# A change to a kernel

A Trainium2 kernel in raw Bass. Each change is traced through the code before it is run; then its result is given, and at the end why.

## The inputs

From the reference program:

~~~python
kernel_name = 'mk_decoder_postln_d2_seqx_r4_19e76b'
~~~

The reference program's inputs, by name, type and shape:

~~~text
x: float32 [4, 512, 512]
fside_BxS2xS2_0: float32 [4, 512, 512]
ctx_1024: float32 [4, 512, 256]
L0_attn_in_proj_w: float32 [2048, 512]
L0_attn_conv_w: float32 [1024, 4]
L0_attn_conv_b: float32 [1024]
L0_attn_x_proj_w: float32 [160, 1024]
L0_attn_dt_proj_w: float32 [1024, 128]
L0_attn_dt_proj_b: float32 [1024]
L0_attn_A_log: float32 [1024, 16]
L0_attn_D: float32 [1024]
L0_attn_out_proj_w: float32 [512, 1024]
L0_ffn_w_gate: float32 [2048, 512]
L0_ffn_w_up: float32 [2048, 512]
L0_ffn_w_down: float32 [512, 2048]
L1_attn_mu_x: float32 [512]
L1_attn_Wx1: float32 [512, 160]
L1_attn_Wx2: float32 [5, 32, 512]
L1_attn_Wr: float32 [512, 256]
L1_attn_Ww1: float32 [512, 64]
L1_attn_Ww2: float32 [64, 256]
L1_attn_bw: float32 [256]
L1_attn_Wk: float32 [512, 256]
L1_attn_Wv: float32 [512, 512]
L1_attn_Wg: float32 [512, 512]
L1_attn_bonus: float32 [32, 8]
L1_attn_gn_w: float32 [16]
L1_attn_gn_b: float32 [16]
L1_attn_Wo: float32 [512, 512]
L1_xattn_in_proj_w: float32 [512, 256]
L1_xattn_conv_w: float32 [512, 1, 4]
L1_xattn_conv_b: float32 [512]
L1_xattn_x_proj_w: float32 [48, 512]
L1_xattn_dt_proj_w: float32 [512, 16]
L1_xattn_dt_proj_b: float32 [512]
L1_xattn_A_log: float32 [512, 16]
L1_xattn_D: float32 [512]
L1_ffn_Wr: float32 [512, 8]
L1_ffn_Wg: float32 [8, 512, 352]
L1_ffn_Wu: float32 [8, 512, 352]
L1_ffn_Wd: float32 [8, 352, 512]
L1_ffn_Sg: float32 [512, 1408]
L1_ffn_Su: float32 [512, 1408]
L1_ffn_Sd: float32 [1408, 512]
L1_ffn_Wsg: float32 [512, 1]
~~~

## The kernel

This version passes the check below. Parts that the changes do not touch are left out, as marked.

~~~python
from contextlib import ExitStack, contextmanager
import concourse.bass as bass
from concourse import mybir
F32 = mybir.dt.float32
BF16 = mybir.dt.bfloat16
ALU = mybir.AluOpType
ACT = mybir.ActivationFunctionType
AX = mybir.AxisListType
P = 128
T = 512
KM = 4
B = 4
NST = 16
GRP = 4
SLOT = 1536
RING = 4
EPS_LN = 1e-5
EPS_Q = 1e-6
QMAX = 127.0
ROUND = 12582912.0
J0, KI0, TR0 = 8, 4, 128
J1, KI1, TR1 = 4, 2, 16
FFN_TILES = 16
# ... lines 24 to 32 stand in the diff
W_MOE = W_PREP0 + 8
NSLOTS = W_MOE + MOE_TILES
PARAMS = {}
_at = 0
for _name, _n in (("cw0", 4 * J0), ("cb0", J0), ("dtb0", J0), ("d0", J0), ("alog0", NST * J0),
                  ("cw1", 4 * J1), ("cb1", J1), ("dtb1", J1), ("d1", J1), ("alog1", NST * J1),
# ... lines 39 to 56 left out
class WeightStream:
    def __init__(self, source, ring, landed, used, first, skip=None):
        self.source, self.ring, self.landed, self.used = source, ring, landed, used
        self.first = first
# ... lines 61 to 70 left out
    def load_until(self, sp, slot, ahead, last):
        while self.issued < min(self.number(slot) + ahead, self.number(last)):
            n = self.issued
            if n >= RING:
                sp.wait_ge(self.used, n - RING + 1)
            source = self.first + n
            if self.skip and source >= self.skip[0]:
                source += self.skip[1] - self.skip[0]
            sp.dma_start(self.ring[:, n % RING, :, :], self.source[source]).then_inc(self.landed[n % RING], 16)
            self.issued += 1
    def wait(self, pe, slot):
        n = self.number(slot)
        pe.wait_ge(self.landed[n % RING], 16 * (n // RING + 1))
        return self.ring[:, n % RING, :, :]
    def done(self, slots=1):
        self.owed += slots
    def tell(self, product):
# ... lines 88 to 93 left out
        self.source, self.split, self.whole, self.parts, self.slots = source, split, whole, parts, slots
    def begin(self, sems):
        self.landed, self.stored = sems[0:RING], sems[RING:2 * RING]
# ... lines 97 to 126 left out
def high(x):
    flat = x.bitcast(BF16)
    if len(x.shape) == 3:
        return flat.rearrange("p k (t two) -> p k t two", two=2)[:, :, :, 1]
    return flat.rearrange("p (t two) -> p t two", two=2)[:, :, 1]
def low(engine, out, x):
    return engine.tensor_tensor(out, x, high(x), ALU.subtract)
def halves(region):
    return region.bitcast(BF16)
def product(k, pe, out, w, at, m, x_hi, x_lo, start, stop, rows=P, tell=False):
    rows = rows if isinstance(rows, slice) else slice(0, rows)
    w_hi, w_lo = w[rows, 0, at:at + m], w[rows, 1, at:at + m]
    mm = pe.matmul(out, w_hi, x_hi, start=start, stop=False)
    if tell:
        k.w.tell(mm)
    pe.matmul(out, w_hi, x_lo, start=False, stop=False)
# ... lines 143 to 226 stand in the diff
                else:
                    pe.wait_ge(gdone, j - 3 - J)
# ... lines 229 to 279 stand in the diff
            pool.tensor_copy(rest_hi, rest[0]).then_inc(parted, 1)
            n = 1
            for rows, depth in ((slice(32, 64), 1), (slice(64, 96), 2)):
                for i in range(depth):
                    pool.wait_ge(parted, n)
                    pool.tensor_tensor(rest[1 - i][rows, :], rest[i][rows, :], rest_hi[rows, :], ALU.subtract).then_inc(parted, 1)
                    pool.wait_ge(parted, n + 1)
                    pool.tensor_copy(rest_hi[rows, :], rest[1 - i][rows, :]).then_inc(parted, 1)
# ... lines 288 to 338 stand in the diff
        y, dt, dtx, aneg = (k.y0, k.dt0, k.dtx0, k.a0) if which == 0 else (k.y1, k.dt1, k.dtx1, k.a1)
    groups = 0 if J is None else (NST // GRP) * J
    with ExitStack() as ctx:
        def sem(name):
            return k.sem(f"{tag}_{name}")
        if splitter:
            splitter.begin([sem(n) for n in splitter.SEMAPHORES])
# ... lines 346 to 348 left out
        gate_mm, up_mm, th, silu, hid, weighted, down = [sem(n) for n in ("gate_mm", "up_mm", "th", "silu", "hid", "weighted", "down")]
        hidlo, xsplit = sem("hidlo"), sem("xsplit")
        bc_mm, bc_in, decay, inp, scanned, read, half, summed = [
            sem(n) for n in ("bc_mm", "bc_in", "decay", "inp", "scanned", "read", "half", "summed")]
        blk = ctx.enter_context(nc.Block())
        t2, h2 = k.hid_t, k.hid_h
        bc = k.bc[:, :].rearrange("p (b s n t) -> p b s n t", b=2, s=2, n=GRP)
        xlo, hlo = (k.moe_xlo, k.moe_hlo) if gated else (k.ffn_xlo, k.ffn_hlo)
        def gate_slot(jt):
# ... lines 358 to 362 left out
        def _(sp):
            stream_block(k, sp, slot + tiles, last)
            if splitter:
                splitter.move(sp)
        @blk.tensor
        def _(pe):
            def broadcast(i):
                ng, r = divmod(i, 2 * GRP)
                row = (r // GRP) * NST + ng * GRP + r % GRP
# ... lines 372 to 375 left out
            def gate(jt):
                wt = k.w.wait(pe, slot + jt)
                if jt >= 2:
                    pe.wait_ge(silu, jt - 1)
                for c in range(KM):
                    mm = product(k, pe, gate_slot(jt), wt, c * P, P, high(k.xr[:, c, :]), xlo[:, c, :], c == 0, c == KM - 1)
                mm.then_inc(gate_mm, 1)
            def up(jt):
                wt = k.w.wait(pe, slot + jt)
                if jt >= 1:
                    pe.wait_ge(hid, jt)
                for c in range(KM):
                    mm = product(k, pe, up_bank, wt, (KM + c) * P, P, high(k.xr[:, c, :]), xlo[:, c, :], c == 0, c == KM - 1,
                                 tell=(c == 0))
                mm.then_inc(up_mm, 1)
            def down_proj(jt):
                wt = k.w.wait(pe, slot + jt)
# ... lines 393 to 419 left out
        def _(act):
# ... lines 421 to 434 left out
            rows = [] if J is None else list(range(2 * NST))
# ... lines 436 to 515 left out
        def _(pool):
            def inputs(s):
# ... lines 518 to 522 left out
                pool.tensor_tensor(h4, bc[:, ng % 2, 0, :, :], dtx[:, j, None, :].broadcast_to([P, GRP, T]), ALU.mult).then_inc(inp, 1)
            def add_output(s):
                for i in range(2):
                    pool.wait_ge(half, s + 1)
                    if s or i:
                        pool.wait_ge(summed, 2 * s + i)
                    pool.tensor_tensor(y[:, s % J, :], y[:, s % J, :], k.hh[s % 2][:, i * T:(i + 1) * T], ALU.add).then_inc(summed, 1)
            if groups:
                inputs(0)
            for step in range(max(tiles, groups)):
                if step + 1 < groups:
                    inputs(step + 1)
                for n in split_now(step):
                    if splitter.by_pool(n):
# ... lines 537 to 552 stand in the diff
                sp.wait_ge(stored, 16)
        @blk.tensor
        def _(pe):
            for c in range(KM):
                pe.wait_ge(res, c + 1)
                mm = pe.matmul(k.ps[:, 4, :] if not k.parts_high else k.ps[:, 0, :], k.meanmat[:], k.xc[:, c, :],
                               start=(c == 0), stop=(c == KM - 1))
                if c == 0:
                    k.w.tell(mm)
            mm.then_inc(mean, 1)
            for c in range(KM):
                pe.wait_ge(sq, c + 1)
                mm = pe.matmul(k.ps[:, 5, :] if not k.parts_high else k.ps[:, 1, :], k.meanmat[:], k.xr[:, c, :],
                               start=(c == 0), stop=(c == KM - 1))
            mm.then_inc(var, 1)
# ... lines 568 to 570 left out
        def _(act):
            for c in range(KM):
                act.wait_ge(cent, c + 1)
                act.activation(k.xr[:, c, :], k.xc[:, c, :], ACT.Square).then_inc(sq, 1)
            act.wait_ge(sq, KM)
            act.activation(k.warm, k.eps, ACT.Ln).then_inc(warm, 1)
            act.wait_ge(var, 1)
            act.activation(k.row[:], var_bank, ACT.Ln, bias=k.eps[:, 0:1]).then_inc(ln, 1)
            act.wait_ge(ln, 1)
            act.activation(k.row[:], k.row[:], ACT.Exp, scale=-0.5).then_inc(rs, 1)
        @blk.vector
        def _(dve):
            for c in range(KM):
                dve.tensor_tensor(k.xc[:, c, :], parts[c], k.xr[:, c, :], ALU.add).then_inc(res, 1)
            dve.wait_ge(mean, 1)
            for c in range(KM):
                dve.tensor_tensor(k.xc[:, c, :], k.xc[:, c, :], mean_bank, ALU.subtract).then_inc(cent, 1)
# ... lines 588 to 630 stand in the diff
        n = kt * P
        xs = R[:, 0:2048].rearrange("p (k t) -> p k t", t=T)[:, 0:kt, :]
        ws = R[:, 2048:4096].rearrange("p (k t) -> p k t", t=T)[:, 0:kt, :]
        q1 = R[:, 4096:8192].rearrange("p (c f) -> p c f", c=8)[:, :, 0:n]
        qb = R[:, 8192:10240].bitcast(BF16).rearrange("p (c f) -> p c f", c=8)[:, :, 0:n]
        qT = R[:, 10240:12288].bitcast(BF16).rearrange("p (s k t) -> p s k t", s=2, t=T)
        sm = R[:, 12288:12416]
        H = R[:, 12800:14848].rearrange("p (c t) -> p c t", t=T)
        A = k.xc[:, :, :]
        psb = k.ps[:, :, :].bitcast(BF16)
        def col(i, m=None):
# ... lines 642 to 650 stand in the diff
            step = [0]
            def chain(ins):
                step[0] += 1
# ... lines 654 to 661 stand in the diff
            chain(dve.tensor_scalar(col(1), col(1), EPS_Q, None, ALU.max))
            chain(dve.reciprocal(col(2), col(1)))
            dve.tensor_tensor(col(3), col(0), col(2), ALU.mult).then_inc(amax, 1)
            dve.wait_ge(sact, 2)
            chain(dve.tensor_scalar(col(4), col(3), EPS_Q, None, ALU.max))
            chain(dve.reciprocal(col(5), col(4)))
            for c in range(kt):
                dve.tensor_scalar(xs[:, c, :], xt[:, c, :], col(5)[:, c:c + 1], None, ALU.mult).then_inc(smooth, 1)
            for c in range(kt):
                dve.tensor_scalar(ws[:, c, :], wt[:, c, :], col(4)[:, c:c + 1], None, ALU.mult).then_inc(smooth, 1)
            for c in range(8):
                dve.wait_ge(turned, c + 1)
                dve.tensor_reduce(col(6, 8)[:, c:c + 1], k.ps[:, c, 0:n], AX.X, ALU.max, apply_absolute_value=True).then_inc(rmax, 1)
            dve.wait_ge(rmax, 8)
            chain(dve.tensor_scalar(col(7, 8), col(6, 8), EPS_Q, 1.0 / QMAX, ALU.max, ALU.mult))
            sc_ins = dve.reciprocal(col(8, 8), col(7, 8))
            sc_ins.then_inc(sc, 1)
            dve.wait_ge(sc, 1)
# ... lines 680 to 686 left out
            for oc in range(4):
                dve.wait_ge(mm_done, oc + 1)
                dst = H[:, oc, :] if hidden else A[:, oc, :]
# ... lines 690 to 738 left out
def mix_inputs(nc, k, slot, last):
    with ExitStack() as ctx:
        dl, mixed, msplit, zmm, zdone, zsplit = [k.sem(f"mixin_{n}") for n in ("delta", "mixed", "msplit", "zmm", "zdone", "zsplit")]
        blk = ctx.enter_context(nc.Block())
        @blk.sync
        def _(sp):
            stream_block(k, sp, slot + 1, last)
# ... lines 746 to 760 left out
        def _(pe):
            wt = k.w.wait(pe, slot)
# ... lines 763 to 771 left out
        def _(act):
            for i, rows in ((0, P), (1, 32)):
                act.wait_ge(zmm, i + 1)
                act.activation(k.z[0:rows, i, :], k.ps[0:rows, i, :], ACT.Tanh).then_inc(zdone, 1)
def mix_projections(nc, k, slot, last):
    with ExitStack() as ctx:
        mus, mult, added, msplit, outp, taken, lowr, lsplit, gth, gdone = [
            k.sem(f"mixp_{n}") for n in ("mus", "mult", "added", "msplit", "outp", "taken", "lowr", "lsplit", "gth", "gdone")]
        blk = ctx.enter_context(nc.Block())
        FIRST = {0: 0, 1: 2, 2: 5, 3: 7, 4: 11}
        @blk.sync
        def _(sp):
            stream_block(k, sp, slot + 7, last)
        @blk.tensor
        def _(pe):
# ... lines 787 to 791 left out
            def mixes(i):
                wt = k.w.wait(pe, slots[i])
                q = 32 * (i % 4)
                for f in range(KM):
                    if i >= 1:
                        pe.wait_ge(mult, (i - 1) * KM + f + 1)
                    product(k, pe, k.ps[:, f, :], wt, f * P, P, high(k.zrow(i)), k.zrow_lo(i), True, True,
                            rows=slice(q, q + 32)).then_inc(mus, 1)
# ... lines 800 to 851 left out
        def _(pool):
            for i in range(5):
                for f in range(KM):
                    pool.wait_ge(mult, i * KM + f + 1)
                    pool.tensor_tensor(k.mx[i % 2][:, f, :], k.mx[i % 2][:, f, :], k.xr[:, f, :], ALU.add).then_inc(added, 1)
# ... lines 857 to 877 left out
        blk = ctx.enter_context(nc.Block())
# ... lines 879 to 881 left out
        def _(sp):
            stream_block(k, sp, slots_end, last)
        @blk.scalar
        def _(act):
            for q in range(2):
                for i in range(4):
                    a = act.activation(k.da[q][:, i, 1:T], k.ew[:, q, 1:T], ACT.Exp, scale=-1.0)
                a.then_inc(decay, 1)
# ... lines 890 to 949 left out
def mix_output(nc, k, slot, last):
    with ExitStack() as ctx:
        bon, bv, osum, mean, cent, sq, var, ln, rs, nrm, aff, gat, gsplit = [
            k.sem(f"mixo_{n}") for n in ("bon", "bv", "osum", "mean", "cent", "sq", "var", "ln", "rs", "nrm", "aff", "gat", "gsplit")]
        warm = k.sem("mixo_warm")
        blk = ctx.enter_context(nc.Block())
        o = k.oo
        @blk.sync
        def _(sp):
            stream_block(k, sp, slot + 2, last)
        @blk.tensor
        def _(pe):
# ... lines 962 to 972 left out
            for c in range(KM):
                if c % 2 == 0:
                    wt = k.w.wait(pe, slot + c // 2)
# ... lines 976 to 1016 left out
def finish_mixer1(nc, k, slots_end, last):
    with ExitStack() as ctx:
        turned, th, zg, yz = [k.sem(f"x1_{n}") for n in ("turned", "th", "zg", "yz")]
        blk = ctx.enter_context(nc.Block())
        @blk.sync
        def _(sp):
            stream_block(k, sp, slots_end, last)
        @blk.tensor
        def _(pe):
            for c in range(4):
                for f in range(KM):
                    mm = pe.transpose(k.ps[:, c, f * P:(f + 1) * P], k.xr[:, f, c * P:(c + 1) * P], k.ident[:])
                mm.then_inc(turned, 1)
        @blk.scalar
        def _(act):
            for c in range(4):
                act.wait_ge(turned, c + 1)
                act.activation(k.xc[:, c, :], k.ps[:, c, :], ACT.Tanh, scale=0.5).then_inc(th, 1)
        @blk.vector
        def _(dve):
            for c in range(4):
                dve.wait_ge(th, c + 1)
                dve.scalar_tensor_tensor(out=k.xc[:, c, :], in0=k.xc[:, c, :], scalar=1.0, in1=k.ps[:, c, :],
                                         op0=ALU.add, op1=ALU.mult).then_inc(zg, 1)
                dve.wait_ge(zg, c + 1)
                dve.scalar_tensor_tensor(out=k.y1[:, c, :], in0=k.xc[:, c, :], scalar=0.5, in1=k.y1[:, c, :],
                                         op0=ALU.mult, op1=ALU.mult).then_inc(yz, 1)
def route(nc, k, slots_end, last):
    with ExitStack() as ctx:
        logits, st, ex, exd, sg, sgd, gates, gmm, gcopy = [
            k.sem(f"route_{n}") for n in ("logits", "st", "ex", "exd", "sg", "sgd", "gates", "gmm", "gcopy")]
        blk = ctx.enter_context(nc.Block())
        S = k.xc[:, 0, :]
# ... lines 1050 to 1052 left out
        def _(sp):
            stream_block(k, sp, slots_end, last)
# ... lines 1055 to 1072 left out
        def _(dve):
# ... lines 1074 to 1091 left out
            for i in range(2):
# ... lines 1093 to 1097 left out
                if i == 0:
                    chain(dve.scalar_tensor_tensor(out=buf(4), in0=buf(6), scalar=-2.0, in1=buf(4), op0=ALU.mult, op1=ALU.add))
            chain(dve.tensor_tensor(buf(6), buf(6), buf(7), ALU.add))
            chain(dve.tensor_tensor(buf(9, 9)[:, :, 0:NEXP], buf(6), buf(3), ALU.mult))
            dve.wait_ge(sgd, 1)
            dve.tensor_scalar(buf(9, 9)[:, :, NEXP:NEXP + 1], buf(8, 1), 1.0, 0.5, ALU.add, ALU.mult).then_inc(gates, 1)
        @blk.scalar
        def _(act):
            lg = k.ps[:, 0, 0:64].rearrange("p (c e) -> p c e", c=4)
            act.wait_ge(ex, 1)
            act.activation(buf(8, 1), lg[:, :, NEXP:NEXP + 1], ACT.Tanh, scale=0.5).then_inc(sgd, 1)
            act.activation(buf(0), buf(0), ACT.Exp).then_inc(exd, 1)
# ... lines 1110 to 1123 stand in the diff
            pool.memset(k.da[1][:, :, 0:1], 0.0).then_inc(ready, 1)
            pool.memset(k.eps[:], EPS_LN).then_inc(ready, 1)
        @blk.scalar
        def _(act):
            act.wait_ge(p_in, 32)
            act.activation(k.a0, k.a0, ACT.Exp)
            act.activation(k.a1, k.a1, ACT.Exp).then_inc(rate, 1)
        @blk.vector
        def _(dve):
            dve.wait_ge(p_in, 32)
# ... lines 1134 to 1138 left out
            dve.tensor_copy(k.identb, k.ident).then_inc(neg, 1)
            dve.wait_ge(rate, 1)
            dve.tensor_scalar(k.a0, k.a0, -1.0, None, ALU.mult)
            dve.tensor_scalar(k.a1, k.a1, -1.0, None, ALU.mult).then_inc(neg, 1)
# ... lines 1143 to 1145 left out
        blk = ctx.enter_context(nc.Block())
        @blk.sync
        def _(sp):
            splitter.move(sp)
        @blk.scalar
        def _(act):
            for n in range(len(splitter.slots)):
                splitter.high_part(act, n)
        @blk.vector
        def _(dve):
            for n in range(len(splitter.slots)):
                if not splitter.by_pool(n):
                    splitter.low_part(dve, n)
        @blk.gpsimd
        def _(pool):
            for n in range(len(splitter.slots)):
                if splitter.by_pool(n):
                    splitter.low_part(pool, n)
def decoder(nc, xT, guwT, ctxT, wstream, params, squares, out):
    with ExitStack() as ctx:
# ... lines 1166 to 1173 left out
        k.y0, k.gs0, k.dt0, k.dtx0 = [tiles(r0, i * 4096, 8) for i in range(4)]
# ... lines 1175 to 1178 left out
        k.y1, k.dt1, k.dtx1 = [tiles(r1, i * 2048, 4) for i in range(3)]
# ... lines 1180 to 1185 left out
        k.z_lo = halves(r1[:, 3072:3584]).rearrange("p (i t) -> p i t", t=T)
        k.zrow = lambda i: k.z[32 * (i % 4):32 * (i % 4) + 32, i // 4, :]
        k.zrow_lo = lambda i: k.z_lo[32 * (i % 4):32 * (i % 4) + 32, i // 4, :]
        k.lowrank_lo = halves(r0[0:64, 13312:13568])
        k.xr, k.xc = [sb(n, [P, KM, T]) for n in ("xr", "xc")]
        k.ctxT = sb("ctxTs", [P, 2, T])
        k.da = [sb(f"da{i}", [P, GRP, T]) for i in range(2)]
        k.hh = [sb(f"hh{i}", [P, GRP * T + 8]) for i in range(2)]
        k.bc = sb("bc", [P, 8192])
        k.mx = [tiles(k.bc, i * 2048, 4) for i in range(2)]
# ... lines 1196 to 1201 stand in the diff
        k.hid_h = [k.xc[:, 2 + i, :] for i in range(2)]
        k.row = sb("row", [P, T])
        k.bc_parts = sb("bc_parts", [96, T], BF16)
        k.sixteenth = sb("sixteenth", [P, 32], BF16)
# ... lines 1206 to 1208 left out
        k.params = sb("params_sb", [P, NPARAM])
        k.squares = sb("squares_sb", [P, 7, P])
        k.ident, k.meanmat, k.headmean = [k.squares[:, i, :] for i in range(3)]
        k.key_sum, k.key_rows = [[k.squares[:, 3 + 2 * i + q, :] for q in range(2)] for i in range(2)]
        k.identb = sb("identb", [P, P], BF16)
        def param(name):
            at, n = PARAMS[name]
# ... lines 1216 to 1222 left out
        k.ps = ctx.enter_context(nc.psum_tensor("ps", [P, 8, T], F32))[:, :, :]
        k.parts_high = False
        @contextmanager
        def cleared(weights_from=None, skip=None):
            with ExitStack() as own:
                held, outer = [], k.sem
                def sem(name):
                    held.append(own.enter_context(nc.semaphore(name)))
                    return held[-1]
                if weights_from is not None:
                    k.w = WeightStream(wsplit, ring, [sem(f"w_landed{i}") for i in range(RING)], sem("w_used"),
                                       weights_from, skip)
                k.sem = sem
                yield
                k.sem = outer
                with nc.Block() as blk:
                    @blk.gpsimd
                    def _(pool):
                        for s in held:
# ... lines 1242 to 1254 stand in the diff
        def sequence(b, ahead):
# ... lines 1256 to 1270 stand in the diff
                    mix_projections(nc, k, W_MIX + 1, last)
                with cleared():
                    mix_scan(nc, k, W_WO, last)
# ... lines 1274 to 1287 stand in the diff
def _cols(a, n):
    return a.reshape(n, P, -1).transpose(1, 0, 2).reshape(P, -1)
def _tiles(np, w, kt, ot, out_major=True):
    t = w.reshape(kt, P, ot, P)
    return (t.transpose(1, 2, 0, 3) if out_major else t.transpose(1, 0, 2, 3)).reshape(P, kt * ot * P)
def _slots(np, i):
    def pad(*parts):
        s = np.zeros((P, SLOT), np.float32)
        at = 0
        for p in parts:
            s[:p.shape[0], at:at + p.shape[1]] = p
            at += p.shape[1]
        return s
# ... lines 1301 to 1309 stand in the diff
                for j in range(n)]
    s += hidden(i["L0_ffn_w_gate"].T, i["L0_ffn_w_up"].T, i["L0_ffn_w_down"].T)
    wx2 = i["L1_attn_Wx2"]
    def at_rows(n):
        a = np.zeros((P, T), np.float32)
        a[32 * (n % 4):32 * (n % 4) + 32] = wx2[n]
        return a
    s += [pad(_cols(i["L1_attn_Wx1"], KM)),
          pad(at_rows(0), _tiles(np, i["L1_attn_Wr"], KM, 2)),
          pad(at_rows(1), _cols(i["L1_attn_Ww1"], KM), i["L1_attn_Ww2"]),
# ... lines 1320 to 1333 left out
def _params(np, i):
    v = {
# ... lines 1336 to 1343 left out
        "rank": np.tile(np.arange(NEXP, 0, -1, dtype=np.float32), (P, 1)),
    }
    return np.ascontiguousarray(np.concatenate([v[n].reshape(P, PARAMS[n][1]) for n in PARAMS], axis=1))
def kernel(**inputs):
# ... lines 1348 to 1351 left out
    turned = lambda a, kt: np.ascontiguousarray(a.transpose(0, 2, 1).reshape(B, kt, P, T).transpose(0, 2, 1, 3))
    xT = turned(i["x"], KM)
    own = [np.eye(32)[16 * q + np.arange(P) // 8] for q in range(2)]
    squares = np.stack([np.eye(P), np.full((P, P), 1 / T), np.tile(np.eye(32), (4, 4)) / 16, *(np.tile(m, (1, 4)) for m in own),
# ... lines 1356 to 1371 left out
~~~

## The check

Each version is built for the chip and then run in the instruction-level simulator with its race detector on. The run must end, and the outputs must be finite and agree with the reference within bounds. A version can fail by a data race, a semaphore race, a deadlock, NaN or inf, wrong values, a read of memory that it has not written, or a refusal by the build. The simulator fills memory that was never written with NaN and refuses most reads of bytes that still belong to an earlier tile.

## Change 1, to the kernel above

~~~diff
--- before.py
+++ after.py
@@ -24,9 +24,8 @@
 NEXP, FEXP = 8, 352
 MOE_TILES = 33
 ROUTED = NEXP * FEXP // P
-W_OUT0 = 0
-W_PREP1 = W_OUT0 + 3
-W_FFN = W_PREP1 + 2
+W_PREP1 = 0
+W_FFN = W_PREP1 + 5
 W_MIX = W_FFN + FFN_TILES
 W_WO = W_MIX + 8
 W_PREP0 = W_WO + 2
@@ -143,84 +142,114 @@
     return pe.matmul(out, w_lo, x_hi, start=False, stop=stop)
 def stream_block(k, sp, slots_end, last=NSLOTS):
     k.w.load_until(sp, slots_end, RING - 1, last)
-def prepare_scan(nc, k, which, slot, last):
+def prepare_scan(nc, k, which, slot, last, loads=()):
     J, KI, TR = ((J0, KI0, TR0), (J1, KI1, TR1))[which]
     xin = (k.xn, k.ctxT)[which]
     xlo = k.xn_lo[:, 0:KI, :]
     ylo = k.y_lo[:, 0:J, :]
     y, dt, dtx = (k.y0, k.dt0, k.dtx0) if which == 0 else (k.y1, k.dt1, k.dtx1)
-    gated = which == 0
-    NG = J if gated else 0
+    NG = J0 if which == 0 else 0
+    NM = J0 if which == 1 else 0
     tiles_per_slot = 3 if which == 0 else J
+    x_slot, low_slot, dt_slot, gate_slot, mixer_slots = (
+        (slot, slot + 3, slot + 4, slot + 5, None), (slot, slot + 2, slot + 2, None, (slot + 1, slot + 3, slot + 4)))[which]
+    first_bank = 4 * which
     cw, cb, dtb, dd = ((k.cw0, k.cb0, k.dtb0, k.d0), (k.cw1, k.cb1, k.dtb1, k.d1))[which]
     with ExitStack() as ctx:
         def sem(name):
             return k.sem(f"prep{which}_{name}")
-        x_in, padded, proj, copied, conv, th, xs = [sem(n) for n in ("x_in", "padded", "proj", "copied", "conv", "th", "xs")]
-        gth, gdone, xproj, low_in, dtp, zread = [sem(n) for n in ("gth", "gdone", "xproj", "low_in", "dtp", "zread")]
+        padded, proj, copied, tap, conv, th, xs = [sem(n) for n in ("padded", "proj", "copied", "tap", "conv", "th", "xs")]
+        gth, gdone, ts_mm, bcs_mm, ts_in, bcs_in = [sem(n) for n in ("gth", "gdone", "ts_mm", "bcs_mm", "ts_in", "bcs_in")]
+        dtp, absd, zread = [sem(n) for n in ("dtp", "absd", "zread")]
         spexp, spln, dtsum, dtxd, yinit = [sem(n) for n in ("spexp", "spln", "dtsum", "dtxd", "yinit")]
         xsplit, ysplit, tsplit, rep, part, parted = [sem(n) for n in ("xsplit", "ysplit", "tsplit", "rep", "part", "parted")]
+        mgate, msplit, loaded = [sem(n) for n in ("mgate", "msplit", "loaded")]
         scratch = k.bc[:, :]
         hp = [scratch[:, i * 516:i * 516 + 515] for i in range(2)]
-        v = [scratch[:, 1100 + i * T:1100 + (i + 1) * T] for i in range(2)]
-        tt = [scratch[:, 2200 + i * T:2200 + (i + 1) * T] for i in range(2)]
-        ts = scratch[0:TR, 3300:3300 + T]
+        v = [scratch[:, 1036 + i * T:1036 + (i + 1) * T] for i in range(3)]
+        tt = [scratch[:, 2572 + i * T:2572 + (i + 1) * T] for i in range(2)]
+        gt = [scratch[:, 7680:7680 + T], k.row]
+        ts = scratch[0:TR, 7168:7168 + T]
         ts_lo = halves(k.hh[0][0:TR, 0:T // 2])
         bcs = k.hh[0][0:2 * NST, 256:256 + T]
         rest = [k.hh[0][0:96, 768 + i * T:768 + (i + 1) * T] for i in range(2)]
         rest_hi = k.bc_parts
+        ym_lo = halves(k.dt0[:, 0:4, :].rearrange("p j t -> p (j t)")).rearrange("p (j t) -> p j t", t=T)
+        half = J // 2
+        dt_banks = (0, 1, 2, 3) if which == 0 else (4, 6, 5)
+        def dt_bank(j):
+            return k.ps[:, dt_banks[j % len(dt_banks)], :]
         blk = ctx.enter_context(nc.Block())
         @blk.sync
         def _(sp):
-            if which == 0:
-                sp.dma_start(k.xn[:], k.x_src).then_inc(x_in, 16)
-            stream_block(k, sp, slot + (8 if which == 0 else 2), last)
+            k.w.load_until(sp, slot + 1, RING - 1, last)
+            for dst, src in loads:
+                sp.dma_start(dst, src).then_inc(loaded, 16)
+            stream_block(k, sp, slot + (8 if which == 0 else 5), last)
+            if loads:
+                sp.wait_ge(loaded, 16 * len(loads))
         @blk.tensor
         def _(pe):
-            if which == 0:
-                pe.wait_ge(x_in, 16)
+            wts = [None]
             def project(j):
-                n, first = (j, slot) if j < J else (j - J, slot + 5)
+                n, first = (j, x_slot) if j < J else (j - J, gate_slot)
                 if n % tiles_per_slot == 0:
                     wts[0] = k.w.wait(pe, first + n // tiles_per_slot)
                 at = (n % tiles_per_slot) * KI * P
                 for c in range(KI):
                     if j == 0:
                         pe.wait_ge(xsplit, c + 1)
-                    mm = product(k, pe, k.ps[:, j % 4, :], wts[0], at + c * P, P, high(xin[:, c, :]), xlo[:, c, :],
+                    mm = product(k, pe, k.ps[:, first_bank + j % 4, :], wts[0], at + c * P, P, high(xin[:, c, :]), xlo[:, c, :],
                                  c == 0, c == KI - 1, tell=(c == 0))
                 mm.then_inc(proj, 1)
                 if n % tiles_per_slot == tiles_per_slot - 1 or n == J - 1:
                     k.w.done()
-            wts = [None]
+            def mix(j):
+                pe.wait_ge(msplit, j + 1)
+                for m in range(KM):
+                    n = j * KM + m
+                    if n % 12 == 0:
+                        wts[0] = k.w.wait(pe, mixer_slots[n // 12])
+                    product(k, pe, k.ps[:, m, :], wts[0], (n % 12) * P, P, high(k.y0[:, j, :]), ym_lo[:, j, :],
+                            j == 0, j == J0 - 1, tell=True)
+                    if n % 12 == 11 or n == J0 * KM - 1:
+                        k.w.done()
             for j in range(J):
                 if j >= 4:
                     pe.wait_ge(copied, j - 3)
                 project(j)
-            s = slot + (3 if which == 0 else 1)
-            wt = k.w.wait(pe, s)
-            pe.wait_ge(ysplit, J)
+            for j in range(min(NM, 3)):
+                mix(j)
+            wt = k.w.wait(pe, low_slot)
             width = TR + 2 * NST
             for c in range(J):
+                pe.wait_ge(ysplit, c + 1)
+                mm = product(k, pe, k.ps[0:TR, 4, :], wt, c * width, TR, high(y[:, c, :]), ylo[:, c, :], c == 0, c == J - 1,
+                             tell=(c == 0))
+            mm.then_inc(ts_mm, 1)
+            for c in range(J):
                 mm = product(k, pe, k.ps[0:2 * NST, 5, :], wt, c * width + TR, 2 * NST, high(y[:, c, :]), ylo[:, c, :],
-                             c == 0, c == J - 1, tell=(c == 0))
-            mm.then_inc(xproj, 1)
-            for c in range(J):
-                mm = product(k, pe, k.ps[0:TR, 4, :], wt, c * width, TR, high(y[:, c, :]), ylo[:, c, :], c == 0, c == J - 1)
-            mm.then_inc(xproj, 1)
-            if which == 0:
+                             c == 0, c == J - 1)
+            mm.then_inc(bcs_mm, 1)
+            if low_slot != dt_slot:
                 k.w.done()
-                wt = k.w.wait(pe, slot + 4)
-            at = 0 if which == 0 else J * width
-            pe.wait_ge(low_in, 1)
-            pe.matmul(k.ps[0:96, 6, :], k.headmean[0:2 * NST, 0:96], bcs, start=True, stop=True).then_inc(rep, 1)
+            for j in range(3, min(NM, 4)):
+                mix(j)
+            if low_slot != dt_slot:
+                wt = k.w.wait(pe, dt_slot)
+            at = 0 if low_slot != dt_slot else J * width
             pe.wait_ge(tsplit, 1)
             for j in range(J):
-                if j >= 4:
-                    pe.wait_ge(zread, j - 3)
-                mm = product(k, pe, k.ps[:, j % 4, :], wt, at + j * P, P, high(ts), ts_lo, True, True, rows=TR)
+                if j == min(2, J - 1):
+                    pe.wait_ge(bcs_in, 1)
+                    pe.matmul(k.ps[0:96, 7, :], k.headmean[0:2 * NST, 0:96], bcs, start=True, stop=True).then_inc(rep, 1)
+                if j >= len(dt_banks):
+                    pe.wait_ge(zread, j + 1 - len(dt_banks))
+                mm = product(k, pe, dt_bank(j), wt, at + j * P, P, high(ts), ts_lo, True, True, rows=TR)
                 mm.then_inc(dtp, 1)
             k.w.done()
+            for j in range(4, NM):
+                mix(j)
             for j in range(J, J + NG):
                 if j < J + 4:
                     pe.wait_ge(zread, j - 3)
@@ -229,51 +258,75 @@
                 project(j)
         @blk.scalar
         def _(act):
+            def copy_x(j):
+                act.wait_ge(proj, j + 1)
+                if j >= 2:
+                    act.wait_ge(conv, 3 * (j - 1))
+                act.activation(hp[j % 2][:, 3:515], k.ps[:, first_bank + j % 4, :], ACT.Copy).then_inc(copied, 1)
+            def first_tap(j):
+                act.wait_ge(copied, j + 1)
+                if j >= 3:
+                    act.wait_ge(xs, j - 2)
+                act.activation(v[j % 3], hp[j % 2][:, 0:T], ACT.Identity, bias=cb[:, j:j + 1],
+                               scale=cw[:, 4 * j:4 * j + 1]).then_inc(tap, 1)
             def silu_tanh(j):
-                act.wait_ge(conv, 4 * (j + 1))
+                act.wait_ge(conv, 3 * (j + 1))
                 if j >= 2:
                     act.wait_ge(xs, j - 1)
-                act.activation(tt[j % 2], v[j % 2], ACT.Tanh).then_inc(th, 1)
-            act.wait_ge(padded, 1)
-            for j in range(J):
-                act.wait_ge(proj, j + 1)
-                if j >= 2:
-                    act.wait_ge(conv, 4 * (j - 1))
-                act.activation(hp[j % 2][:, 3:515], k.ps[:, j % 4, :], ACT.Copy).then_inc(copied, 1)
-                if j >= 1:
-                    silu_tanh(j - 1)
-            silu_tanh(J - 1)
-            act.wait_ge(xproj, 1)
-            act.activation(bcs, k.ps[0:2 * NST, 5, :], ACT.Copy).then_inc(low_in, 1)
-            act.wait_ge(xproj, 2)
-            act.activation(ts, k.ps[0:TR, 4, :], ACT.Copy).then_inc(low_in, 1)
-            act.wait_ge(rep, 1)
-            act.activation(rest[0], k.ps[0:96, 6, :], ACT.Copy, scale=256.0).then_inc(part, 1)
-            def softplus():
-                act.wait_ge(spexp, 2)
-                for i in range(2):
-                    act.activation(dt[:, i * J // 2:(i + 1) * J // 2, :], dt[:, i * J // 2:(i + 1) * J // 2, :], ACT.Ln,
-                                   bias=1.0).then_inc(spln, 1)
-            for j in range(J):
-                act.wait_ge(dtp, j + 1)
-                act.activation(dt[:, j, :], k.ps[:, j % 4, :], ACT.Abs, bias=dtb[:, j:j + 1])
-                act.activation(dtx[:, j, :], k.ps[:, j % 4, :], ACT.Relu, bias=dtb[:, j:j + 1]).then_inc(zread, 1)
-            act.wait_ge(zread, J)
-            half = J // 2
-            for i in range(2):
-                act.activation(dt[:, i * half:(i + 1) * half, :], dt[:, i * half:(i + 1) * half, :], ACT.Exp, scale=-1.0).then_inc(spexp, 1)
-            for j in range(NG):
+                act.activation(tt[j % 2], v[j % 3], ACT.Tanh).then_inc(th, 1)
+            def gate_tanh(j):
                 act.wait_ge(proj, J + j + 1)
                 if j >= 2:
                     act.wait_ge(gdone, j - 1)
-                act.activation(tt[j % 2], k.ps[:, (J + j) % 4, :], ACT.Tanh, scale=0.5).then_inc(gth, 1)
-                if j == NG // 2 - 1:
-                    softplus()
-            if not NG:
-                softplus()
+                act.activation(gt[j % 2], k.ps[:, (J + j) % 4, :], ACT.Tanh, scale=0.5).then_inc(gth, 1)
+            def skip_term(i):
+                act.wait_ge(dtxd, i + 1)
+                for j in range(i * half, (i + 1) * half):
+                    act.activation(y[:, j, :], y[:, j, :], ACT.Copy, scale=dd[:, j:j + 1]).then_inc(yinit, 1)
+            act.wait_ge(padded, 1)
+            for j in range(J):
+                copy_x(j)
+                if j >= 2:
+                    silu_tanh(j - 2)
+                first_tap(j)
+            silu_tanh(J - 2)
+            silu_tanh(J - 1)
+            act.wait_ge(ts_mm, 1)
+            act.activation(ts, k.ps[0:TR, 4, :], ACT.Copy).then_inc(ts_in, 1)
+            act.wait_ge(bcs_mm, 1)
+            act.activation(bcs, k.ps[0:2 * NST, 5, :], ACT.Copy).then_inc(bcs_in, 1)
+            for j in range(J):
+                if j == min(2, J - 1):
+                    act.wait_ge(rep, 1)
+                    act.activation(rest[0], k.ps[0:96, 7, :], ACT.Copy, scale=256.0).then_inc(part, 1)
+                act.wait_ge(dtp, j + 1)
+                act.activation(dt[:, j, :], dt_bank(j), ACT.Abs, bias=dtb[:, j:j + 1]).then_inc(absd, 1)
+            for i in range(2):
+                act.wait_ge(absd, (i + 1) * half)
+                act.activation(dt[:, i * half:(i + 1) * half, :], dt[:, i * half:(i + 1) * half, :], ACT.Exp, scale=-1.0).then_inc(spexp, 1)
+            for j in range(min(NG, 2)):
+                gate_tanh(j)
+            for i in range(2):
+                act.wait_ge(spexp, i + 1)
+                act.activation(dt[:, i * half:(i + 1) * half, :], dt[:, i * half:(i + 1) * half, :], ACT.Ln, bias=1.0).then_inc(spln, 1)
+            for j in range(2, min(NG, 4)):
+                gate_tanh(j)
+            skip_term(0)
+            for j in range(4, min(NG, 6)):
+                gate_tanh(j)
+            skip_term(1)
+            for j in range(6, NG):
+                gate_tanh(j)
         @blk.gpsimd
         def _(pool):
+            def mixer_low(j):
+                pool.wait_ge(mgate, j + 1)
+                low(pool, ym_lo[:, j, :], k.y0[:, j, :]).then_inc(msplit, 1)
+            for j in range(min(NM, 2)):
+                mixer_low(j)
             for j in range(J):
+                for n in range(2 * j + 2, min(NM, 2 * j + 4)):
+                    mixer_low(n)
                 pool.wait_ge(xs, j + 1)
                 low(pool, ylo[:, j, :], y[:, j, :]).then_inc(ysplit, 1)
             pool.wait_ge(part, 1)
@@ -288,51 +341,55 @@
                     n += 2
         @blk.vector
         def _(dve):
-            if which == 0:
-                dve.wait_ge(x_in, 16)
+            def mixer_gate(j):
+                dve.scalar_tensor_tensor(out=k.y0[:, j, :], in0=k.y0[:, j, :], scalar=0.5, in1=k.gs0[:, j, :],
+                                         op0=ALU.mult, op1=ALU.mult).then_inc(mgate, 1)
+            def finish_x(j):
+                dve.wait_ge(th, j + 1)
+                dve.scalar_tensor_tensor(out=y[:, j, :], in0=tt[j % 2], scalar=1.0, in1=v[j % 3],
+                                         op0=ALU.add, op1=ALU.mult).then_inc(xs, 1)
             for c in range(KI):
                 low(dve, xlo[:, c, :], xin[:, c, :]).then_inc(xsplit, 1)
             dve.memset(scratch[:, 0:3], 0.0)
             dve.memset(scratch[:, 516:519], 0.0).then_inc(padded, 1)
+            for j in range(min(NM, 2)):
+                mixer_gate(j)
             for j in range(J):
-                dve.wait_ge(copied, j + 1)
-                if j >= 2:
-                    dve.wait_ge(xs, j - 1)
-                dve.tensor_scalar(v[j % 2], hp[j % 2][:, 0:T], cw[:, 4 * j:4 * j + 1], cb[:, j:j + 1], ALU.mult, ALU.add).then_inc(conv, 1)
+                dve.wait_ge(tap, j + 1)
                 for c in range(1, 4):
-                    dve.wait_ge(conv, 4 * j + c)
-                    dve.scalar_tensor_tensor(out=v[j % 2], in0=hp[j % 2][:, c:c + T], scalar=cw[:, 4 * j + c:4 * j + c + 1],
-                                             in1=v[j % 2], op0=ALU.mult, op1=ALU.add).then_inc(conv, 1)
+                    if c > 1:
+                        dve.wait_ge(conv, 3 * j + c - 1)
+                    dve.scalar_tensor_tensor(out=v[j % 3], in0=hp[j % 2][:, c:c + T], scalar=cw[:, 4 * j + c:4 * j + c + 1],
+                                             in1=v[j % 3], op0=ALU.mult, op1=ALU.add).then_inc(conv, 1)
+                for n in range(2 * j + 2, min(NM, 2 * j + 4)):
+                    mixer_gate(n)
                 if j >= 1:
-                    dve.wait_ge(th, j)
-                    dve.scalar_tensor_tensor(out=y[:, j - 1, :], in0=tt[(j - 1) % 2], scalar=1.0, in1=v[(j - 1) % 2],
-                                             op0=ALU.add, op1=ALU.mult).then_inc(xs, 1)
-            dve.wait_ge(th, J)
-            dve.scalar_tensor_tensor(out=y[:, J - 1, :], in0=tt[(J - 1) % 2], scalar=1.0, in1=v[(J - 1) % 2],
-                                     op0=ALU.add, op1=ALU.mult).then_inc(xs, 1)
-            dve.wait_ge(low_in, 2)
+                    finish_x(j - 1)
+            finish_x(J - 1)
+            dve.wait_ge(ts_in, 1)
             low(dve, ts_lo, ts).then_inc(tsplit, 1)
+            for j in range(J):
+                dve.wait_ge(absd, j + 1)
+                dve.tensor_scalar(dtx[:, j, :], dt_bank(j), dtb[:, j:j + 1], 0.0, ALU.add, ALU.max).then_inc(zread, 1)
             def gate(j):
                 dve.wait_ge(gth, j + 1)
-                dve.scalar_tensor_tensor(out=k.gs0[:, j, :], in0=tt[j % 2], scalar=1.0, in1=k.ps[:, (J + j) % 4, :],
+                dve.scalar_tensor_tensor(out=k.gs0[:, j, :], in0=gt[j % 2], scalar=1.0, in1=k.ps[:, (J + j) % 4, :],
                                          op0=ALU.add, op1=ALU.mult).then_inc(gdone, 1)
             def rates(i):
-                part = slice(i * J // 2, (i + 1) * J // 2)
+                part = slice(i * half, (i + 1) * half)
                 dve.wait_ge(spln, i + 1)
+                dve.wait_ge(zread, (i + 1) * half)
                 dve.tensor_tensor(dt[:, part, :], dt[:, part, :], dtx[:, part, :], ALU.add).then_inc(dtsum, 1)
                 dve.wait_ge(dtsum, i + 1)
                 dve.tensor_tensor(dtx[:, part, :], dt[:, part, :], y[:, part, :], ALU.mult).then_inc(dtxd, 1)
-                dve.wait_ge(dtxd, i + 1)
-                for j in range(i * J // 2, (i + 1) * J // 2):
-                    dve.tensor_scalar(y[:, j, :], y[:, j, :], dd[:, j:j + 1], None, ALU.mult).then_inc(yinit, 1)
-            for j in range(NG // 2):
+            for j in range(min(NG, 2)):
                 gate(j)
-            if NG:
-                gate(NG // 2)
             rates(0)
-            for j in range(NG // 2 + 1, NG):
+            for j in range(2, min(NG, 4)):
                 gate(j)
             rates(1)
+            for j in range(4, NG):
+                gate(j)
 def hidden_and_scan(nc, k, tag, tiles, slot, which, gated, last, splitter=None):
     J = None if which is None else (J0, J1)[which]
     if which is not None:
@@ -537,16 +594,21 @@
                         splitter.low_part(pool, n)
                 if step < groups:
                     add_output(step)
-def layer_norm(nc, k, tag, parts, slots_end, last, store=None):
+def layer_norm(nc, k, tag, parts, slots_end, last, store=None, load=None):
     with ExitStack() as ctx:
         def sem(name):
             return k.sem(f"{tag}_{name}")
         warm = sem("warm")
-        res, mean, cent, sq, var, ln, rs, out, stored = [sem(n) for n in ("res", "mean", "cent", "sq", "var", "ln", "rs", "out", "stored")]
+        res, mean, cent, sq, var, ln, rs, out, stored, loaded = [
+            sem(n) for n in ("res", "mean", "cent", "sq", "var", "ln", "rs", "out", "stored", "loaded")]
         blk = ctx.enter_context(nc.Block())
         @blk.sync
         def _(sp):
+            if load is not None:
+                sp.dma_start(*load).then_inc(loaded, 16)
             stream_block(k, sp, slots_end, last)
+            if load is not None:
+                sp.wait_ge(loaded, 16)
             if store is not None:
                 sp.wait_ge(out, KM)
                 sp.dma_start(store, k.xr[:]).then_inc(stored, 16)
@@ -588,43 +650,12 @@
             dve.wait_ge(rs, 1)
             for c in range(KM):
                 dve.tensor_tensor(k.xr[:, c, :], k.xc[:, c, :], k.row[:], ALU.mult).then_inc(out, 1)
-def finish_mixer0(nc, k, slot, last):
-    with ExitStack() as ctx:
-        ygate, ysplit, res = k.sem("mix0_ygate"), k.sem("mix0_ysplit"), k.sem("mix0_res")
-        blk = ctx.enter_context(nc.Block())
-        @blk.sync
-        def _(sp):
-            stream_block(k, sp, slot + 3, last)
-            sp.dma_start(k.xr, k.x_now).then_inc(res, 16)
-            sp.wait_ge(res, 16)
-        @blk.vector
-        def _(dve):
-            for j in range(J0):
-                dve.scalar_tensor_tensor(out=k.y0[:, j, :], in0=k.y0[:, j, :], scalar=0.5, in1=k.gs0[:, j, :],
-                                         op0=ALU.mult, op1=ALU.mult).then_inc(ygate, 1)
-        @blk.gpsimd
-        def _(pool):
-            for j in range(J0):
-                pool.wait_ge(ygate, j + 1)
-                low(pool, k.y_lo[:, j, :], k.y0[:, j, :]).then_inc(ysplit, 1)
-        @blk.tensor
-        def _(pe):
-            for j in range(J0):
-                pe.wait_ge(ysplit, j + 1)
-                for m in range(KM):
-                    n = j * KM + m
-                    if n % 12 == 0:
-                        wt = k.w.wait(pe, slot + n // 12)
-                    product(k, pe, k.ps[:, m, :], wt, (n % 12) * P, P, high(k.y0[:, j, :]), k.y_lo[:, j, :],
-                            j == 0, j == J0 - 1, tell=True)
-                    if n % 12 == 11 or n == J0 * KM - 1:
-                        k.w.done()
-def quant_linear(nc, k, tag, kt, xt, wt, load, hidden, slots_end, last):
+def quant_linear(nc, k, tag, kt, xt, wt, hidden, slots_end, last):
     with ExitStack() as ctx:
         def sem(name):
             return k.sem(f"{tag}_{name}")
-        w_in, amax, st, sact, smooth, turned, rmax, sc, q, back, copied, mm_done, scale_bc, bc_copied, out, hth, hact = [
-            sem(n) for n in ("w_in", "amax", "st", "sact", "smooth", "turned", "rmax", "sc", "q", "back", "copied",
+        amax, st, sact, smooth, turned, rmax, sc, q, back, copied, mm_done, scale_bc, bc_copied, out, hth, hact = [
+            sem(n) for n in ("amax", "st", "sact", "smooth", "turned", "rmax", "sc", "q", "back", "copied",
                              "mm_done", "scale_bc", "bc_copied", "out", "hth", "hact")]
         blk = ctx.enter_context(nc.Block())
         R = k.r0
@@ -642,9 +673,6 @@
             return sm[:, i * 8:i * 8 + (kt if m is None else m)]
         @blk.sync
         def _(sp):
-            if load is not None:
-                for dst, src in load:
-                    sp.dma_start(dst, src).then_inc(w_in, 16)
             stream_block(k, sp, slots_end, last)
         @blk.vector
         def _(dve):
@@ -654,8 +682,6 @@
                 ins.then_inc(st, 1)
                 dve.wait_ge(st, step[0])
             dve.tensor_reduce(col(0), xt, AX.X, ALU.max, apply_absolute_value=True).then_inc(amax, 1)
-            if load is not None:
-                dve.wait_ge(w_in, 16 * len(load))
             dve.tensor_reduce(col(1), wt, AX.X, ALU.max, apply_absolute_value=True).then_inc(amax, 1)
             dve.wait_ge(amax, 2)
             chain(dve.tensor_scalar(col(0), col(0), EPS_Q, None, ALU.max))
@@ -1110,14 +1136,17 @@
             for e in range(NEXP + 1):
                 act.wait_ge(gmm, e + 1)
                 act.activation(k.gates[:, e, :], k.ps[:, 1 + e % 4, :], ACT.Copy).then_inc(gcopy, 1)
-def set_constants(nc, k, params_src, squares_src):
+def set_constants(nc, k, params_src, squares_src, loads):
     with ExitStack() as ctx:
-        p_in, ready, rate, neg = [k.sem(f"const_{n}") for n in ("p_in", "ready", "rate", "neg")]
+        p_in, ready, rate, neg, loaded = [k.sem(f"const_{n}") for n in ("p_in", "ready", "rate", "neg", "loaded")]
         blk = ctx.enter_context(nc.Block())
         @blk.sync
         def _(sp):
             sp.dma_start(k.params[:], params_src).then_inc(p_in, 16)
             sp.dma_start(k.squares[:], squares_src).then_inc(p_in, 16)
+            for dst, src in loads:
+                sp.dma_start(dst, src).then_inc(loaded, 16)
+            sp.wait_ge(loaded, 16 * len(loads))
         @blk.gpsimd
         def _(pool):
             pool.memset(k.da[0][:, :, 0:1], 0.0)
@@ -1196,6 +1225,7 @@
         k.mx_lo = [halves(k.bc[:, 4096 + i * 1024:5120 + i * 1024]).rearrange("p (c t) -> p c t", t=T) for i in range(2)]
         k.vv_lo = k.mx_lo[0]
         k.xn = tiles(k.bc, 4096, 4)
+        k.guw = k.xn
         k.xn_lo = halves(k.bc[:, 6144:7168]).rearrange("p (c t) -> p c t", t=T)
         k.y_lo = halves(k.hh[1][:, 0:2048]).rearrange("p (c t) -> p c t", t=T)
         k.hid_t = [k.xc[:, i, :] for i in range(2)]
@@ -1242,13 +1272,12 @@
                             pool.sem_clear(s)
         k.sem = None
         with cleared(W_PREP0):
-            set_constants(nc, k, params, squares)
+            set_constants(nc, k, params, squares, [(k.xn, xT[0]), (k.ctxT, ctxT[0])])
             ring_parts = [ring[:, i, :, :] for i in range(RING)]
             spare = lambda region: [region[:, i * SLOT:(i + 1) * SLOT] for i in range(RING)]
             split_weights(nc, k, WeightSplitter(wstream, wsplit, spare(r1), ring_parts, range(W_PREP0, W_MOE)))
-            k.x_src = xT[0]
             prepare_scan(nc, k, 0, W_PREP0, W_MOE)
-            others = [*range(W_OUT0, W_PREP0), *range(W_MOE, NSLOTS)]
+            others = [*range(W_PREP1, W_PREP0), *range(W_MOE, NSLOTS)]
             hidden_and_scan(nc, k, "first", 0, W_MOE, 0, False, W_MOE,
                             WeightSplitter(wstream, wsplit, spare(r1), ring_parts, others))
         banks = [k.ps[:, c, :] for c in range(KM)]
@@ -1256,15 +1285,12 @@
             last = NSLOTS
             with cleared(0, None if ahead else (W_PREP0, W_MOE)):
                 with cleared():
-                    k.x_now = xT[b]
-                    finish_mixer0(nc, k, W_OUT0, last)
-                    layer_norm(nc, k, "ln0", banks, W_PREP1, last)
-                    guw = k.bc[:, 0:KM * T].rearrange("p (c t) -> p c t", t=T)
-                    quant_linear(nc, k, "q0", KM, k.xr, guw, [(guw, guwT[b]), (k.ctxT, ctxT[b])], True, W_PREP1, last)
-                    quant_linear(nc, k, "q1", 2, k.xc[:, 0:2, :], k.ctxT, None, False, W_PREP1, last)
-                    layer_norm(nc, k, "ln1", [k.xc[:, c, :] for c in range(KM)], W_PREP1, last)
+                    prepare_scan(nc, k, 1, W_PREP1, last, [(k.xr, xT[b]), (k.guw, guwT[b])])
+                    layer_norm(nc, k, "ln0", banks, W_FFN, last)
+                    quant_linear(nc, k, "q0", KM, k.xr, k.guw, True, W_FFN, last)
+                    quant_linear(nc, k, "q1", 2, k.xc[:, 0:2, :], k.ctxT, False, W_FFN, last)
+                    layer_norm(nc, k, "ln1", [k.xc[:, c, :] for c in range(KM)], W_FFN, last)
                 with cleared():
-                    prepare_scan(nc, k, 1, W_PREP1, last)
                     hidden_and_scan(nc, k, "ffn", FFN_TILES, W_FFN, 1, False, last)
                     layer_norm(nc, k, "ln2", banks, W_MIX, last)
                     mix_inputs(nc, k, W_MIX, last)
@@ -1274,14 +1300,15 @@
                     mix_output(nc, k, W_WO, last)
                     layer_norm(nc, k, "ln3", banks, W_PREP0, last)
                     finish_mixer1(nc, k, W_PREP0, last)
-                    layer_norm(nc, k, "ln4", [k.y1[:, c, :] for c in range(KM)], W_PREP0, last)
+                    layer_norm(nc, k, "ln4", [k.y1[:, c, :] for c in range(KM)], W_PREP0, last,
+                               load=(k.xn, xT[b + 1]) if ahead else None)
                 with cleared():
                     if ahead:
-                        k.x_src = xT[b + 1]
                         prepare_scan(nc, k, 0, W_PREP0, last)
                     route(nc, k, W_MOE, last)
                     hidden_and_scan(nc, k, "moe", MOE_TILES, W_MOE, 0 if ahead else None, True, last)
-                    layer_norm(nc, k, "ln5", banks, last, last, store=out[b])
+                    layer_norm(nc, k, "ln5", banks, last, last, store=out[b],
+                               load=(k.ctxT, ctxT[b + 1]) if ahead else None)
         with nc.Fori(0, B - 1) as b:
             sequence(b, True)
         sequence(B - 1, False)
@@ -1301,9 +1328,11 @@
     def split(w, cols, n):
         return [pad(w[:, j * cols:min((j + 1) * cols, w.shape[1])]) for j in range(n)]
     by_v = lambda w: w.reshape(T, 32, 16).transpose(0, 2, 1).reshape(T, T)
-    s = split(_tiles(np, i["L0_attn_out_proj_w"].T, J0, KM, False), SLOT, 3)
-    s += [pad(_tiles(np, i["L1_xattn_in_proj_w"].T, 2, 4)),
-          pad(_cols(i["L1_xattn_x_proj_w"].T, 4), i["L1_xattn_dt_proj_w"].T)]
+    mixer0 = split(_tiles(np, i["L0_attn_out_proj_w"].T, J0, KM, False), SLOT, 3)
+    s = [pad(_tiles(np, i["L1_xattn_in_proj_w"].T, 2, 4)),
+         mixer0[0],
+         pad(_cols(i["L1_xattn_x_proj_w"].T, 4), i["L1_xattn_dt_proj_w"].T),
+         *mixer0[1:]]
     def hidden(g, u, d):
         n = g.shape[1] // P
         return [pad(_tiles(np, g[:, j * P:(j + 1) * P], KM, 1), _tiles(np, u[:, j * P:(j + 1) * P], KM, 1), d[j * P:(j + 1) * P])
~~~

### Trace

1. The diff in order.
 - Constants: W_PREP1 = 0, W_FFN = 5.
 - `prepare_scan`: new slot map, `first_bank = 4 * which`, three `v` buffers, `gt`, `ym_lo` in dt0, `dt_banks`, mixer-0 projection folded in, and semaphores tap, absd, mgate, msplit, ts_in, bcs_in, loaded.
 - ACT takes the first tap and the skip term. DVE takes the relu.
 - `layer_norm` gains `load`. `finish_mixer0` is removed. `quant_linear` loses its load.
 - `set_constants` loads xn and ctxT. `k.guw = k.xn`.
 - The sequence order and `_slots` are reordered.

2. Weight slots. `_slots` emits in_proj, mixer0[0], x/dt_proj, mixer0[1], mixer0[2], so five slots. The which=1 map is x at 0, low and dt at 2, mixers at 1, 3, 4.
 - One mixer slot holds 1536/128 = 12 tiles. mix(0..2) covers n=0..11 and ends with `done()`. mix(3) covers n=12..15 on slot 3; mix(7) ends at n=31.
 - In slot 2, x_proj takes 4*48 = 192 columns, and `at = J * width` = 192. Matches.

3. Can the ring overwrite slot 2 while mix(3) is already on slot 3? Stream number 6 reuses ring entry 2 and waits for used >= 3. The third `done()` follows the dt loop, since mix(3) reaches no done. `wt` and `wts[0]` are separate names. It holds.

4. Can SP stall? `load_until(slot + 1, RING - 1)` issues n=0..3 without a wait in prep 1. `stream_block(slot+5)` goes to n=7, needing used >= 4; slot 3's done is told at n=24. In prep 0 the first call needs the s earlier slots told, and ln3's first mean matmul has told them. n=s+10 needs s+7, told by a gate product after the second gate slot. PE never waits on `loaded`. No cycle.

5. SBUF columns in bc: hp 0..1031, v 1036..2572, tt 2572..3596, xn/guw 4096..6144, xn_lo 6144..7168, ts 7168..7680, gt[0] 7680..8192. In prep 1 the DMA into guw touches none of the scratch. `ym_lo` needs 8*512 bf16 = 2048 words, which is dt0[:, 0:4]. dt0 is dead after the scan.

6. PSUM for which=1. Projections j=0..3 use banks 4..7 and the mixer uses 0..3.
 - ts writes bank 4 after ysplit 1, hence after copied 1. bcs writes bank 5 after ysplit 4.
 - dt j=0 uses bank 4 after tsplit (ts_in). j=1 uses bank 6, already copied. j=2 uses bank 5 after `pe.wait_ge(bcs_in, 1)`. j=3 uses bank 4 after zread 1. rep uses bank 7, free since copied 4.
 - ACT reads bank j, then DVE waits absd j+1 on it while ACT moves to another bank. This respects the bank rule in the Trainium skill's PSUM page.

7. PSUM for which=0. dt banks are 0..3. j=4 waits zread 1; j=7 waits zread 4. Gate j=8 waits zread 5 (bank 0, last used by dt j=4); j=11 waits zread 8; j=12 waits gdone 1. rep on bank 7 has no other user.

8. Convolution. copy_x(2) waits conv 3, the end of tile 0, and tap 1 precedes that. `first_tap(3)` reuses v[0] and waits xs 1. silu_tanh(2) waits conv 9 and xs 1.
 - By hand: ACT does copy0, tap0, copy1, tap1, copy2, silu0, tap2, copy3 (conv 6), silu1, tap3 (xs 1). DVE does conv0, conv1, finish0 (th 1), conv2 (tap 3), finish1 (th 2). finish1 needs silu1, which needs only conv 6.
 - For J=8 the last trip copies x7 after conv 18, runs silu5, then tap 7 after xs 5. It proceeds.

9. Does ACT now read the pads unordered? `first_tap` reads columns 0:3 and follows `act.wait_ge(padded, 1)`. That increment sits on the second memset of the same DVE queue, which the skill calls strict FIFO. The first memset carries no increment of its own; it finishes no later in FIFO completion. DVE's own accumulating taps chain by conv 3*j+c-1.

10. Mixer hand-off. DVE gates 0,1, then 2,3 at trip 0, 4,5 at trip 1, 6,7 at trip 2. Pool lows 2,3 in trip 0 before `wait_ge(xs, 1)`. PE mix(2) needs msplit 3, which needs mgate 3 from trip 0. The Pool trip needs nothing from PE's mix. No loop.

11. Softplus and skip. Abs, Exp after absd, Ln after spexp, then `rates` after spln and zread. The skip term rewrites y after dtxd i+1. All PE reads of y precede dtp, hence absd. Pool's reads precede ysplit.
 - Gates for which=0: DVE runs 0,1, rates(0), 2,3, rates(1), 4.. and ACT runs 0,1, Ln, 2,3, skip0, 4,5, skip1, 6,7. gate_tanh(4) needs gdone 3, available before rates(1); skip1 needs rates(1), whose inputs exist. No circle.

12. Operands. `ACT.Copy` with a `[P,1]` scale and `Identity` with pointer bias and scale: ScalarE takes pointer scale and bias. tensor_scalar with pointer and immediate is legal. `gt[1] = k.row` is bare, as `k.xr` already was for a DMA. Pool touches only SBUF.

13. Data moved in time. xn for b+1 arrives in ln4's block, whose SP waits `loaded`, and prep 0 reads it next. ctxT for b+1 arrives in ln5, after q1 of sequence b; the first comes from set_constants. xr arrives in prep 1 after ln5's store was waited for, and ln0 reads it.
 - Two DMAs share `loaded`, but only the full 32 is awaited.

14. Do y1, dt1, dtx1 and bc_parts survive ln0, q0, q1 and ln1? Shown quant buffers lie in r0 up to 14848, plus xc and PSUM; layer norm uses xc, xr and row. y1..dtx1 lie in r1. Part of quant_linear is left out, so bc_parts cannot be confirmed there. Banks 0..3 hold the mixer sum until ln0, whose means use 4 and 5.

15. Weighed up, no printed line yields a fault. The riskiest new access is dt j=2 into bank 5 over the B/C rows, closed by `pe.wait_ge(bcs_in, 1)`. Residual risk lies in the unprinted quant lines and in the Copy operand form. The forecast is a pass.

Verdict before the run: it passes the check (chance of passing: 82 in 100).

### Result

The version passed the check.

## Why change 1 passed

A near version failed with a data race:

~~~text
PsumBankConflict: PSUM bank conflict (core 0): Activation READ(ps) and the earlier PE WRITE(ps) both use PSUM bank 5, partitions 0-31, and nothing orders them: the earlier instruction is PE instruction #399 and engine Activation is only synchronized with PE instructions through #381.
Prior Instruction I-2478 :  PE Matmult out=[dt.float32@ps_set+2560:[[4096, 128], [1, 512]]] in=[dt.bfloat16@bc_set+14337:[[16384, 16], [2, 512]], dt.bfloat16@ring_set+8000:[[12288, 16], [1, 128]]] start_tensor_calc=False stop_tensor_calc=True tile_size=(32, 128) tile_position=(0, 0)  update:S[prep1_dtp]++1
[cut]
~~~

From that version to this one:

~~~diff
--- before.py
+++ after.py
@@ -177,4 +177,7 @@
         ym_lo = halves(k.dt0[:, 0:4, :].rearrange("p j t -> p (j t)")).rearrange("p (j t) -> p j t", t=T)
         half = J // 2
+        dt_banks = (0, 1, 2, 3) if which == 0 else (4, 6, 5)
+        def dt_bank(j):
+            return k.ps[:, dt_banks[j % len(dt_banks)], :]
         blk = ctx.enter_context(nc.Block())
         @blk.sync
@@ -241,12 +244,7 @@
                     pe.wait_ge(bcs_in, 1)
                     pe.matmul(k.ps[0:96, 7, :], k.headmean[0:2 * NST, 0:96], bcs, start=True, stop=True).then_inc(rep, 1)
-                bank = j % 4
-                if which == 1:
-                    bank = 4 + j % 3
-                    if j >= 3:
-                        pe.wait_ge(zread, j - 2)
-                elif j >= 4:
-                    pe.wait_ge(zread, j - 3)
-                mm = product(k, pe, k.ps[:, bank, :], wt, at + j * P, P, high(ts), ts_lo, True, True, rows=TR)
+                if j >= len(dt_banks):
+                    pe.wait_ge(zread, j + 1 - len(dt_banks))
+                mm = product(k, pe, dt_bank(j), wt, at + j * P, P, high(ts), ts_lo, True, True, rows=TR)
                 mm.then_inc(dtp, 1)
             k.w.done()
@@ -259,6 +257,4 @@
                     pe.wait_ge(gdone, j - 3 - J)
                 project(j)
-        def dt_bank(j):
-            return k.ps[:, j % 4 if which == 0 else 4 + j % 3, :]
         @blk.scalar
         def _(act):
@@ -383,4 +379,5 @@
                 part = slice(i * half, (i + 1) * half)
                 dve.wait_ge(spln, i + 1)
+                dve.wait_ge(zread, (i + 1) * half)
                 dve.tensor_tensor(dt[:, part, :], dt[:, part, :], dtx[:, part, :], ALU.add).then_inc(dtsum, 1)
                 dve.wait_ge(dtsum, i + 1)
~~~

The tightest place is PSUM bank 5 in the second scan's preparation. The B/C rows are summed there and ACT copies them out with `act.activation(bcs, k.ps[0:2 * NST, 5, :], ACT.Copy).then_inc(bcs_in, 1)`. PE waits for `bcs_in` only at `j == min(2, J - 1)`, which is j = 2 for J = 4. `dt_banks = ... (4, 6, 5)` gives bank 5 to exactly that trip, and the wait precedes its product. The earlier trips use banks 4 and 6.

The near version used `4 + j % 3`, so j = 1 wrote bank 5 before the wait. The message names a PE write at ps+2560, which is 5 × 512, with an update of `prep1_dtp`, against an Activation read of bank 5, partitions 0-31. The count fits: `mix(3)` issues 12 matmuls, dt j = 0 three and dt j = 1 three, so 18 lead from #381 to #399. The ACT instruction's id is not shown, but that count identifies the B/C copy.

The rule comes from the message and from the Trainium skill's PSUM page: two engines on one bank and quadrant must be ordered. On trn2 the page reports an error and wrong data when they collide. The near version was not run on a chip.

The trace in hindsight. The forecast was right. Step 6 decided it: it walked banks 4, 6, 5, 4 and placed `pe.wait_ge(bcs_in, 1)` before the j = 2 write. Step 15 then named that same access as the riskiest one. Recounted: the ring waits, the scratch columns, the bank reuse and the convolution order all agree with the code. Step 14 left `bc_parts` open because part of `quant_linear` is not printed; the pass settles that for the simulator, as it does the operand form doubted in step 15. Step 4 also rests on the unprinted `number`.

To carry over. When PSUM banks are reassigned in a loop that holds a wait at one particular trip, list bank per trip beside that wait, and check that each bank's last reader on another engine is waited for before the trip that overwrites it.
